# A change to a kernel

A Trainium2 kernel in raw Bass. Each change is traced through the code before it is run; then its result is given, and at the end why.

## The inputs

From the reference program:

~~~python
kernel_name = 'mk_xattn_ffn_d1_seqx_r8_a8bc39'
~~~

The reference program's inputs, by name, type and shape:

~~~text
x: float32 [8, 128, 256]
ctx_2048: float32 [8, 128, 256]
L0_xattn_Wh: float32 [2, 128, 128]
L0_xattn_wg_w: float32 [256, 256]
L0_xattn_wo_w: float32 [256, 256]
L0_xattn_gn_gamma: float32 [256]
L0_xattn_gn_beta: float32 [256]
L0_ffn_gate_w: float32 [64, 256]
L0_ffn_w_gate_up: float32 [64, 352, 256]
L0_ffn_w_down: float32 [64, 256, 176]
L0_ffn_ws_gate_up: float32 [704, 256]
L0_ffn_ws_down: float32 [256, 352]
~~~

## The kernel

This version passes the check below. Parts that the changes do not touch are left out, as marked.

~~~python
import numpy as np
import concourse.bass as bass
from concourse import mybir
from contextlib import ExitStack
B, S, D = 8, 128, 256
N = B * S
H, HD = 2, 128
KD = D // 128
E, F, TOPK = 64, 176, 6
SF = 2 * F
FC = 88
LN_EPS, GN_EPS, TOP_EPS = 1e-5, 1e-3, 1e-20
MAXE = N // 128
BLK = MAXE + 1
COLS = (MAXE - 1) * E
EXTRA = (N * TOPK) // 128
TILES = E + EXTRA
ROW = 272
F1, F2 = 128, F - 128
UG = 64
GUW = 2 * F1 + UG + F2
WROW = KD * GUW + D
R = 16
U = R
GRP = 8
XR = 8
YR = 8
NACC = 4
MC = 4
MW = B * D // MC
LOOK_X, LOOK_R = XR - 1, 3
ZROWS = 8
STEPS = B + 5
P_BANK, V_BANK, SCORE = (2, 3, 6, 7), (4, 5, 0, 2), (3, 6)
X_BANK, W_BANK = (0, 1, 0, 1), (0, 3, 0, 3)
HALF = 4 * S
def program(nc, x, ctxT, Wh, wg, wo, gam, bet, gw, wa, wb, wsg, wsd, cst, out):
    f32, i32, u32 = mybir.dt.float32, mybir.dt.int32, mybir.dt.uint32
    ALU, ACT, AX = mybir.AluOpType, mybir.ActivationFunctionType, mybir.AxisListType
    xs = nc.dram_tensor("x_slots", [E * N, ROW], f32).ap()
    xm = xs[0:128 * E, :].rearrange("(r e) c -> r e c", e=E)
    acc = [out] + [nc.dram_tensor(f"acc_{j}", [N + 128, D], f32).ap() for j in range(1, NACC)]
    lst_d = nc.dram_tensor("tile_list", [128, 2], i32).ap()
    with ExitStack() as ctx:
        def sb(name, shape, dt=f32):
            return ctx.enter_context(nc.sbuf_tensor(name, shape, dt))
        def sem(name):
            return ctx.enter_context(nc.semaphore(name))
        X = sb("X", [128, B, D])
        CT = sb("CT", [128, H, N])
        XN = sb("XN", [128, B, D])
        XNT = sb("XNT", [128, KD, N])
        PT = sb("PT", [128, H, N])
        HX = sb("HX", [128, B, ROW])
        HN, HID, HE, HW = HX[:, :, 0:D], HX[:, :, D], HX[:, :, D + 1:D + 1 + TOPK], HX[:, :, D + 1 + TOPK:D + 1 + 2 * TOPK]
        VXG = sb("VXG", [128, XR * ROW])
        V = VXG[:, 0:H * B * HD].rearrange("p (h b e) -> p h b e", h=H, b=B)
        XG = VXG[:, :].rearrange("p (g c) -> p g c", g=XR)
        XO = HX
        HT = CT
        WR = XN[:, :, :].rearrange("p b d -> p (b d)").rearrange("p (k n) -> p k n", k=KD)
        SH = XNT[:, :, :].rearrange("p k n -> p (k n)").rearrange("p (b d) -> p b d", b=B)
        YN = PT[:, :, :].rearrange("p h n -> p (h n)").rearrange("p (b d) -> p b d", b=B)
        WH3 = sb("WH3", [128, 3 * H * HD])
        WH, WHT, WW = (WH3[:, j * H * HD:(j + 1) * H * HD].rearrange("p (h e) -> p h e", h=H) for j in range(3))
        WGT = sb("WGT", [128, KD, D])
        WOT = sb("WOT", [128, KD, D])
        GWT = sb("GWT", [128, KD, E])
        WSG = sb("WSG", [128, KD, 2 * SF])
        WSD = sb("WSD", [FC, SF // FC, D])
        GAM = sb("GAM", [128, KD])
        BET = sb("BET", [128, KD])
        CST = sb("CST", [128, 512])
        IDN, TRI, MASK = CST[:, 0:128], CST[:, 128:256], CST[:, 256:512]
        ONE = sb("ONE", [128, 128])
        IOE = sb("IOE", [128, BLK * E])
        THR = sb("THR", [128, COLS])
        RANKS = sb("RANKS", [128, BLK * E])
        SPARE = sb("SPARE", [128, 3])
        PM64 = sb("PM64", [128, 1])
        PMIN = sb("PMIN", [128, 1])
        ZERO = sb("ZERO", [128, 512])
        PID = sb("PID", [128, B], i32)
        SHARE = sb("SHARE", [128, 4, TOPK])
        WT = sb("WT", [128, 4])
        SLOT = sb("SLOT", [128, B, TOPK], i32)
        ATB = sb("ATB", [128, 3 * H * S])
        AT, AT0, AT1 = (ATB[:, j * H * S:(j + 1) * H * S].rearrange("p (h s) -> p h s", h=H) for j in range(3))
        VAL = ATB[:, 0:BLK * E]
        DMP = WH3[:, 0:BLK * E]
        NHALF = sb("NHALF", [128, 1])
# ... lines 92 to 94 left out
        STG = sb("STG", [128, B, 6])
        MVG = sb("MVG", [128, B, 2])
        VE1 = sb("VE1", [128, B])
        VEG = sb("VEG", [128, B])
        VE2 = sb("VE2", [128, 1])
        RSG = sb("RSG", [128, B])
        NBG = sb("NBG", [128, B])
# ... lines 102 to 104 left out
        ZG = sb("ZG", [128, 2, KD, 128])
        ZT = sb("ZT", [128, 2, KD, 128])
        NM = sb("NM", [128, 1])
        EX = sb("EX", [128, E])
        ZS = sb("ZS", [128, 1])
        TOP = sb("TOP", [128, 8])
        IDX = sb("IDX", [128, 8], u32)
        TS = sb("TS", [128, 1])
        TD = sb("TD", [128, 1])
        RT = sb("RT", [128, 1])
        OH = sb("OH", [128, 2, TOPK, E])
        XI = OH[:, :, :, :].rearrange("p n j e -> p (n j e)")[:, 0:BLK * E]
        SEL = sb("SEL", [128, TOPK, E])
        RK = sb("RK", [128, TOPK])
        M = sb("M", [128, 2, E])
        MS = sb("MS", [128, B + 1, E])
        WARM = sb("WARM", [128, 1])
        SEX = sb("SEX", [128, SF])
        SSG = sb("SSG", [128, SF])
        SAC = sb("SAC", [128, SF])
        SACT = sb("SACT", [FC, SF // FC, 128])
        OVF = sb("OVF", [128, COLS])
        PRE = sb("PRE", [128, COLS])
        LE = sb("LE", [128, COLS])
        CNT = sb("CNT", [128, 1])
        LST = sb("LST", [128, 2], i32)
        XIR = sb("XIR", [128, U], i32)
        TT = sb("TT", [1, 2], i32)
        LROW = sb("LROW", [1, 256], i32)
        IDR = sb("IDR", [128, U], i32)
        YS = YN
        XT = sb("XT", [128, 2, KD, 128])
        SG = sb("SG", [128, 2, 2, 128])
        AC = sb("AC", [128, 2, 2, 128])
        WA = sb("WA", [128, R * WROW])
        WB = sb("WB", [128, R * D])
        SUM = [X[:, :, :].rearrange("p b d -> p (b d)"), CT[:, :, :].rearrange("p h n -> p (h n)"),
               XN[:, :, :].rearrange("p b d -> p (b d)"), XNT[:, :, :].rearrange("p k n -> p (k n)")]
        ZROW = WA[:, (R - 3) * WROW:(R - 3) * WROW + ZROWS * ROW]
        RANK, ZB, WO, STB, LOGIT, GATE, UP, SDB = range(8)
        PS = ctx.enter_context(nc.psum_tensor("PS", [128, 8, 512], f32))
# ... lines 146 to 152 left out
        s_lg, s_nm, s_ex, s_m, s_rk, s_slot = (sem(n) for n in ("s_lg", "s_nm", "s_ex", "s_m", "s_rk", "s_slot"))
        s_sgu, s_sex, s_sact, s_st, s_stc, s_sd, s_shc = (
            sem(n) for n in ("s_sgu", "s_sex", "s_sact", "s_st", "s_stc", "s_sd", "s_shc"))
        s_v1, s_r1, s_vg, s_rg, s_nb, s_yn, s_v2, s_r2 = (
            sem(n) for n in ("s_v1", "s_r1", "s_vg", "s_rg", "s_nb", "s_yn", "s_v2", "s_r2"))
        s_cnt, s_list, s_lstd, s_lrow = sem("s_cnt"), sem("s_list"), sem("s_lstd"), sem("s_lrow")
        s_tsc, s_ost, s_share = sem("s_tsc"), sem("s_ost"), sem("s_share")
        s_xi, s_xinit, s_wbz = sem("s_xi"), sem("s_xinit"), sem("s_wbz")
        s_dve = sem("s_dve")
        s_w = [sem(f"s_w{u}") for u in range(GRP)]
        s_g = [sem(f"s_g{u}") for u in range(XR)]
        s_og = [sem(f"s_og{u}") for u in range(XR)]
        s_acc = [sem(f"s_acc{u}") for u in range(NACC)]
        s_id, s_xr, s_xt2, s_gate, s_gu, s_sg, s_act, s_d, s_y = (
            sem(n) for n in ("m_id", "m_xr", "m_xt", "m_gate", "m_gu", "m_sg", "m_act", "m_d", "m_y"))
# ... lines 168 to 170 left out
        block = ctx.enter_context(nc.Block())
        def late_tiles(eng, T, tile, t=E):
            with eng.If(T > t):
                tile(t // U, t % U)
                if t + 1 < TILES - 1:
                    late_tiles(eng, T, tile, t + 1)
        def sums_of(j):
            return acc[j][0:N, :].rearrange("(p r) d -> p (r d)", p=128)
        def scattered(eng, T, j):
            eng.wait_ge(s_acc[j], (T + (NACC - 1 - j)) // NACC * 16)
        def sums_in(eng, j, landed):
            for c in range(MC):
                eng.dma_start(SUM[j][:, c * MW:(c + 1) * MW], sums_of(j)[:, c * MW:(c + 1) * MW]).then_inc(landed[c], 16)
        def ge(eng, s, v):
            if not isinstance(v, int) or v > 0:
                eng.wait_ge(s, v)
        def rows_loaded(eng, i, w):
            if isinstance(i, int) and i * U + w >= E:
                eng.wait_ge(s_og[w % XR], i * (16 * U // XR) + (16 * (w // XR + 1) - 16 * E // XR))
            else:
                eng.wait_ge(s_g[w % XR], i * (16 * U // XR) + 16 * (w // XR + 1))
        def slot_rows(i, w):
            return (XO if isinstance(i, int) and i * U + w >= E else XG)[:, w % XR, :]
        def heads_of(b):
            return PS[:, 4 + b // 2, (b % 2) * D:(b % 2 + 1) * D]
        @block.sync
        def _(sp):
            def x_in(half):
                sp.dma_start(X[:, 4 * half:4 * half + 4, :], x[:, 4 * half:4 * half + 4, :]).then_inc(ld[f"x{half}"], 16)
            def ctx_in(half):
                cols = slice(half * HALF, (half + 1) * HALF)
                sp.dma_start(CT[:, :, cols], ctxT[:, :, cols]).then_inc(ld[f"ctx{half}"], 16)
# ... lines 203 to 222 left out
            def shared_out(s):
                sp.wait_ge(s_shc, s + 1)
                sp.dma_start(acc[1][s * S:(s + 1) * S, :], SH[:, s, :]).then_inc(s_ost, 16)
            def load(u, e):
                big, rest = ((wa[e], wb[e]) if isinstance(e, int) else
                             (wa[bass.ds(e, 1)].rearrange("o p n -> (o p) n"), wb[bass.ds(e, 1)].rearrange("o p n -> (o p) n")))
                sp.dma_start(WA[:, u * WROW:(u + 1) * WROW], big).then_inc(s_w[u % GRP], 16)
                sp.dma_start(WB[0:F2, u * D:(u + 1) * D], rest).then_inc(s_w[u % GRP], 16)
            def load_next(i, u, e):
                sp.wait_ge(s_d, i * U + (u - R + 1))
                sp.sem_inc(s_sp)
                sp.wait_ge(s_w[u % GRP], i * (32 * U // GRP) + 32 * (u // GRP))
                sp.sem_inc(s_sp)
                load(u, e)
# ... lines 237 to 242 left out
            for j in range(2, NACC):
                sp.dma_start(acc[j].rearrange("(p r) d -> p r d", p=128),
                             ZERO[:, 0:D].unsqueeze(1).to_broadcast([128, BLK, D])).then_inc(s_init, 16)
            for i in range(B + 2):
                if i < B:
                    sp.wait_ge(s_x2, i + 1)
                    sp.dma_start(out[i * S:(i + 1) * S, :], X[:, i, :]).then_inc(s_ost, 16)
                if i >= 5:
                    shared_out(i - 5)
            sp.wait_ge(s_list, 1)
            sp.dma_start(lst_d, LST[:]).then_inc(s_lstd, 16)
            shared_out(B - 3)
            for s in range(B - 2, B):
                shared_out(s)
            sp.wait_ge(s_lstd, 16)
            sp.dma_start(LROW[:], lst_d.rearrange("(o t) c -> o (t c)", o=1)).then_inc(s_lrow, 16)
            T = sp.value_load(TT[0:1, 0:1], min_val=E, max_val=TILES - 1)
            sp.wait_ge(s_lrow, 16)
            with sp.Fori(1, E // U) as i:
                for u in range(U):
                    load_next(i, u, i * U + u)
            def load_late(i, u):
                e = sp.value_load(LROW[0:1, bass.ds(i * (2 * U) + (2 * u + 1), 1)], min_val=0, max_val=E - 1)
                load_next(i, u, e)
            load_late(E // U, 0)
            late_tiles(sp, T, lambda i, u: load_late(i + (u + 1) // U, (u + 1) % U))
            for j, landed in ((2, s_sum2), (3, s_sum3), (0, s_sum0), (1, s_sum1)):
                scattered(sp, T, j)
                sums_in(sp, j, landed)
            dst = out[0:N, :].rearrange("(p r) d -> p (r d)", p=128)
            for c in range(MC):
# ... lines 274 to 277 left out
        def _(pool):
            nc.gpsimd.memset(ZERO[:], 0.0).then_inc(s_init, 2)
            nc.gpsimd.memset(ONE[:], 1.0)
            nc.gpsimd.memset(MS[:, 0, :], 0.0)
            nc.gpsimd.memset(NHALF[:], -0.5)
            nc.gpsimd.memset(HX[:, :, D + 1 + 2 * TOPK:ROW], 0.0)
            nc.gpsimd.iota(PID[:], [[S, B]], base=0, channel_multiplier=1)
            nc.gpsimd.iota(RANKS[:], [[128, BLK], [0, E]], base=0, channel_multiplier=1,
                           allow_small_or_imprecise_dtypes=True)
# ... lines 287 to 306 left out
            def group_scale(g):
                c = slice(2 * g, 2 * g + 2)
                pool.wait_ge(s_vg, g + 1)
                nc.gpsimd.tensor_tensor(RSG[:, c], VEG[:, c], minus_half[:, 0:2], ALU.pow).then_inc(s_rg, 1)
            group_scale(0)
            for i in range(B + 2):
# ... lines 313 to 315 left out
                for j in range(TOPK):
                    if j == 2 and i == 2:
                        group_scale(3)
                    if j == 2 and i < B:
                        pool.wait_ge(s_v2, i + 1)
                        ge(pool, s_h, i)
                        nc.gpsimd.tensor_tensor(RS2[:], VE2[:], NHALF[:], ALU.pow).then_inc(s_r2, 1)
                    if 0 <= k:
                        if j == 0:
                            if k == 0:
                                pool.wait_ge(s_xinit, 17)
                            pool.wait_ge(s_slot, k + 1)
                        pool.indirect_dma_start(xs, bass.IndirectOffsetOnAxis(ap=SLOT[:, k, j:j + 1], axis=0),
                                                HX[:, k, :], None).then_inc(s_tsc, 16)
            def gather(i, w):
                t = i * U
                pool.wait_ge(s_xi, t + (w - E + 1))
                if t + w >= E + XR:
                    pool.wait_ge(s_act, t + (w - XR + 1))
                pool.sem_inc(s_turn)
                pool.indirect_dma_start(XO[:, w % XR, :].bitcast(i32), None, xs.bitcast(i32),
                                        bass.IndirectOffsetOnAxis(ap=XIR[:, w % U:w % U + 1], axis=0)).then_inc(s_og[w % XR], 16)
            def step(i, u):
                t = i * U
                if isinstance(i, int) and i == 0 and u == 0:
                    pool.wait_ge(s_init, 3 + NACC * 16)
                    pool.wait_ge(s_ost, 32 * B)
                if isinstance(i, int) and i == E // U - 1 and u % 2 == 0:
                    gather(E // U, u // 2)
                pool.wait_ge(s_id, t + (u + 1))
                pool.sem_inc(s_turn)
                pool.wait_ge(s_y, t + (u + 1))
                ge(pool, s_acc[u % NACC], i * (16 * U // NACC) + 16 * (u // NACC))
                pool.sem_inc(s_turn)
                pool.indirect_dma_start(acc[u % NACC],
                                        bass.IndirectOffsetOnAxis(ap=IDR[:, u:u + 1], axis=0),
                                        YS[:, u % YR, :], None, compute_op=ALU.add).then_inc(s_acc[u % NACC], 16)
            for u in range(U):
                step(0, u)
            with pool.Fori(1, E // U - 1) as i:
                for u in range(U):
                    step(i, u)
            for u in range(U):
                step(E // U - 1, u)
            pool.wait_ge(s_list, 1)
            T = pool.value_load(TT[0:1, 0:1], min_val=E, max_val=TILES - 1)
            def late_step(i, u):
                step(i, u)
                if i * U + u + XR < TILES + LOOK_R:
                    with pool.If(T > i * U + (u + XR - LOOK_R)):
                        gather(i, u + XR)
# ... lines 367 to 370 left out
        def _(act):
            def product(j):
                act.wait_ge(s_p, j + 1)
                nc.scalar.copy(PT[:, j % 2, (j // 2) * HALF:(j // 2 + 1) * HALF], PS[:, P_BANK[j], :]).then_inc(s_pc, 1)
            def value(g):
                act.wait_ge(s_v, g + 1)
                nc.scalar.copy(V[:, :, 2 * g:2 * g + 2, :],
                               PS[:, V_BANK[g], :].rearrange("p (h b e) -> p h b e", h=H, b=2)).then_inc(s_vc, 1)
            def relu_gate(g):
                act.wait_ge(s_wr, g + 1)
                nc.scalar.activation(WR[:, g % 2, (g // 2) * HALF:(g // 2 + 1) * HALF], PS[:, W_BANK[g], :],
                                     ACT.Relu).then_inc(s_wrc, 1)
            def normalise(b):
                act.wait_ge(s_nb, b // 2 + 1)
                nc.scalar.activation(YN[:, b, :], heads_of(b), ACT.Identity,
                                     bias=NBG[:, b:b + 1], scale=RSG[:, b:b + 1]).then_inc(s_yn, 1)
            def affine(b):
                act.wait_ge(s_zt, b + 1)
                ge(act, s_z, b - 1)
                for k in range(KD):
                    last = nc.scalar.activation(ZG[:, b % 2, k, :], PS[:, ZB, k * 128:(k + 1) * 128], ACT.Identity,
                                                bias=BET[:, k:k + 1], scale=GAM[:, k:k + 1])
                last.then_inc(s_zg, 1)
            act.wait_ge(s_wt, 1)
            nc.scalar.copy(WHT, PS[:, 0, 0:256].rearrange("p (h e) -> p h e", h=H)).then_inc(s_wtc, 1)
            act.wait_ge(s_ww, 1)
            nc.scalar.copy(WW, PS[:, 1, 0:256].rearrange("p (h e) -> p h e", h=H)).then_inc(s_wwc, 1)
            for j in range(2):
                product(j)
# ... lines 400 to 415 left out
            for i in range(STEPS):
# ... lines 417 to 421 left out
                if 0 <= i - 4 < B:
                    s = i - 4
                    act.wait_ge(s_st, s + 1)
                    ge(act, s_sd, s)
                    nc.scalar.copy(SACT[:], PS[0:FC, STB, :].rearrange("p (c n) -> p c n", c=SF // FC)).then_inc(s_stc, 1)
                if 0 <= i - 5 < B:
                    s = i - 5
                    act.wait_ge(s_sd, s + 1)
                    nc.scalar.copy(SH[:, s, :], PS[:, SDB, 0:D]).then_inc(s_shc, 1)
                if 0 <= i - 1 < B:
                    r = i - 1
# ... lines 433 to 451 left out
                if i in (2, 3):
                    normalise(2 * i)
                    normalise(2 * i + 1)
            def x_load(w, e):
                rows = xm[:, e, :] if isinstance(e, int) else xm[:, bass.ds(e, 1), :].rearrange("r o c -> r (o c)")
                act.dma_start(XG[:, w % XR, :], rows).then_inc(s_g[w % XR], 16)
            def rows_in(t, w):
                ge(act, s_xr, t + (w + 1))
                ge(act, s_gu, t + (w - 1))
                nc.scalar.copy(XT[:, w % 2, :, :],
                               PS[:, w % 2, 0:256].rearrange("p (k n) -> p k n", k=KD)).then_inc(s_xt2, 1)
            def silu(t, w):
                act.wait_ge(s_gate, t + (w + 1))
                ge(act, s_act, t + (w - 1))
                nc.scalar.activation(SG[:, w % 2, 0, :], PS[:, 2 + w % 2, 0:128], ACT.Silu)
                nc.scalar.activation(SG[0:F2, w % 2, 1, :], PS[0:F2, 2 + w % 2, 128:256], ACT.Silu).then_inc(s_sg, 1)
            def step(i, u):
                t = i * U
                silu(t, u + 1)
                w = u + LOOK_X
                if not isinstance(i, int) or t + w < E:
                    ge(act, s_act, t + (w - XR + 1))
                    act.sem_inc(s_xturn)
                    x_load(w, t + w)
                finish_step(i, u)
            def late_step(i, u):
                silu(i * U, u + 1)
                finish_step(i, u)
            def finish_step(i, u):
                t = i * U
                rows_in(t, u + LOOK_R)
                act.wait_ge(s_d, t + (u + 1))
                n = u - YR
                ge(act, s_acc[n % NACC], i * (16 * U // NACC) + 16 * (n // NACC + 1))
                act.wait_ge(s_share, t + (u + 1))
                nc.scalar.activation(YS[:, u % YR, :], PS[:, 6 + u % 2, 0:D], ACT.Copy,
                                     scale=WT[:, u % 4:u % 4 + 1]).then_inc(s_y, 1)
            act.wait_ge(s_tsc, 16 * TOPK * B)
            for w in range(LOOK_X):
                x_load(w, w)
            rows_in(0, 0)
            rows_in(0, 1)
            silu(0, 0)
            rows_in(0, 2)
            for u in range(U):
# ... lines 497 to 503 left out
            T = act.value_load(TT[0:1, 0:1], min_val=E, max_val=TILES - 1)
            late_tiles(act, T, late_step)
        @block.vector
        def _(dve):
            count = [0]
            def tick(ins):
                count[0] += 1
                ins.then_inc(s_dve, 1)
                return count[0]
            def need(n):
                dve.wait_ge(s_dve, n)
            def link(ins):
                need(tick(ins))
            v = nc.vector
            def x_stats(half):
                c = slice(4 * half, 4 * half + 4)
                dve.wait_ge(ld[f"x{half}"], 16)
                for b in range(4 * half, 4 * half + 4):
                    n = tick(v.bn_stats(ST1[:, b, :], X[:, b, :]))
                need(n)
                for b in range(4 * half, 4 * half + 4):
                    n = tick(v.bn_aggr(MV1[:, b, :], ST1[:, b, :]))
                need(n)
                v.tensor_scalar(VE1[:, c], MV1[:, c, 1], LN_EPS, None, ALU.add).then_inc(s_v1, 1)
# ... lines 528 to 547 left out
            def group_stats(g):
                c = slice(2 * g, 2 * g + 2)
                dve.wait_ge(s_o, g + 1)
                for b in (2 * g, 2 * g + 1):
                    n = tick(v.bn_stats(STG[:, b, :], heads_of(b)))
                need(n)
                for b in (2 * g, 2 * g + 1):
                    n = tick(v.bn_aggr(MVG[:, b, :], STG[:, b, :]))
                need(n)
                v.tensor_scalar(VEG[:, c], MVG[:, c, 1], GN_EPS, None, ALU.add).then_inc(s_vg, 1)
            def group_bias(g):
                c = slice(2 * g, 2 * g + 2)
                dve.wait_ge(s_rg, g + 1)
                v.scalar_tensor_tensor(NBG[:, c], MVG[:, c, 0], -1.0, RSG[:, c], ALU.mult, ALU.mult).then_inc(s_nb, 1)
            def h_rows(b):
                dve.wait_ge(s_r2, b + 1)
                v.tensor_scalar(HN[:, b, :], X[:, b, :], MV2[:, 0:1], RS2[:, 0:1],
                                ALU.subtract, ALU.mult).then_inc(s_h, 1)
            def list_tiles():
                dve.wait_ge(s_cnt, 1)
                link(v.tensor_tensor(OVF[:].rearrange("p (k e) -> p k e", e=E),
                                     PS[:, LOGIT, 0:E].unsqueeze(1).to_broadcast([128, MAXE - 1, E]),
                                     THR[:].rearrange("p (k e) -> p k e", e=E), ALU.is_gt))
                link(v.tensor_tensor_scan(PRE[:], OVF[:], ZERO[:, 0:COLS], 0.0, ALU.add, ALU.add))
                link(v.tensor_scalar(LE[:], PRE[:], PM64[:, 0:1], 0.0, ALU.is_le, ALU.add, accum_out=CNT[:, 0:1]))
                link(v.tensor_tensor(CNT[:], CNT[:], PMIN[:], ALU.add))
                link(v.tensor_copy(LST[:, 0:1], CNT[:]))
                v.tensor_scalar(TT[:, 0:1], PRE[0:1, COLS - 1:COLS], float(E), None, ALU.add)
                v.tensor_copy(TT[:, 1:2], PRE[0:1, COLS - 1:COLS])
                v.tensor_scalar(LST[:, 1:2], LST[:, 0:1], E - 1, None, ALU.bitwise_and).then_inc(s_list, 1)
            def mark_rows():
                dve.wait_ge(s_cnt, 1)
                link(v.tensor_tensor(VAL.rearrange("p (k e) -> p k e", e=E),
                                     PS[:, LOGIT, 0:E].unsqueeze(1).to_broadcast([128, BLK, E]),
                                     RANKS[:].rearrange("p (k e) -> p k e", e=E), ALU.is_gt))
                v.tensor_scalar(DMP, VAL, SPARE[:, 1:2], SPARE[:, 0:1], ALU.mult, ALU.add)
            def overflow_rows(part):
                if part == 0:
                    n = tick(v.scalar_tensor_tensor(XI.rearrange("p (k e) -> p k e", e=E),
                                                    RANKS[:].rearrange("p (k e) -> p k e", e=E), float(E),
                                                    IOE[:, 0:E].unsqueeze(1).to_broadcast([128, BLK, E]), ALU.mult, ALU.add))
                elif part == 1:
                    n = tick(v.scalar_tensor_tensor(XI, XI, SPARE[:, 2:3], VAL, ALU.subtract, ALU.mult))
                else:
                    n = tick(v.tensor_scalar(XI, XI, SPARE[:, 2:3], None, ALU.add))
                return n
# ... lines 594 to 597 left out
            for i in range(STEPS):
# ... lines 599 to 607 left out
                if k is not None:
                    dve.wait_ge(s_rk, k + 1)
                    sel = tick(v.tensor_tensor(SEL[:], OH[:, k % 2, :, :],
                                               PS[:, RANK, 0:E].unsqueeze(1).to_broadcast([128, TOPK, E]), ALU.mult))
                    need(sel)
                    link(v.tensor_reduce(RK[:], SEL[:], AX.X, ALU.add))
                    v.scalar_tensor_tensor(SLOT[:, k, :], RK[:], float(E), HE[:, k, :],
                                           ALU.mult, ALU.add).then_inc(s_slot, 1)
                if i < 3:
                    group_stats(1 + i)
                if r is not None:
                    dve.wait_ge(s_lg, r + 1)
                    v.tensor_reduce(NM[:], PS[:, LOGIT, 0:E], AX.X, ALU.max, negate=True).then_inc(s_nm, 1)
                if b is not None:
                    dve.wait_ge(s_wo, b + 1)
                    v.tensor_tensor(X[:, b, :], PS[:, WO, 0:D], X[:, b, :], ALU.add).then_inc(s_x2, 1)
                if r is not None:
                    dve.wait_ge(s_ex, r + 1)
# ... lines 626 to 636 left out
                if r is not None:
                    need(idx)
                    idf = tick(v.tensor_copy(HE[:, r, :], IDX[:, 0:TOPK]))
                    need(ts)
                    td = tick(v.scalar_tensor_tensor(TD[:], ZS[:], TOP_EPS, TS[:], ALU.mult, ALU.add))
                if b is not None:
                    need(mv)
                    v.tensor_scalar(VE2[:], MV2[:, 1:2], LN_EPS, None, ALU.add).then_inc(s_v2, 1)
                if r is not None:
                    need(idf)
                    oh = tick(v.tensor_tensor(OH[:, r % 2, :, :], IOE[:, 0:E].unsqueeze(1).to_broadcast([128, TOPK, E]),
                                              HE[:, r, :].unsqueeze(2).to_broadcast([128, TOPK, E]), ALU.is_equal))
                    need(td)
                    rt = tick(v.reciprocal(RT[:], TD[:]))
                    need(oh)
# ... lines 652 to 655 left out
                    need(m)
                    v.tensor_tensor(MS[:, r + 1, :], MS[:, r, :], M[:, r % 2, :], ALU.add).then_inc(s_m, 1)
                if i == 0:
                    group_bias(1)
# ... lines 660 to 672 left out
            def rows_to(t, w, col, src):
                c = slice(col, col + 1) if isinstance(col, int) else bass.ds(col, 1)
                v.scalar_tensor_tensor(IDR[:, w % U:w % U + 1], src[:, D:D + 1].bitcast(i32), VAL[:, c], DMP[:, c],
                                       ALU.mult, ALU.add).then_inc(s_id, 1)
                ge(dve, s_y, t + (w - 3))
                v.scalar_tensor_tensor(SHARE[:, w % 4, :], src[:, D + 1:D + 1 + TOPK], IOE[:, c],
                                       src[:, D + 1 + TOPK:D + 1 + 2 * TOPK], ALU.is_equal, ALU.mult,
                                       accum_out=WT[:, w % 4:w % 4 + 1]).then_inc(s_share, 1)
            def hidden(t, w):
                dve.wait_ge(s_sg, t + (w + 1))
                dve.wait_ge(s_gu, t + (w + 1))
                ge(dve, s_d, t + (w - 1))
                v.tensor_tensor(AC[:, w % 2, 0, :], SG[:, w % 2, 0, :], PS[:, 4 + w % 2, 0:128], ALU.mult)
                v.tensor_tensor(AC[0:F2, w % 2, 1, :], SG[0:F2, w % 2, 1, :], PS[UG:UG + F2, 2 + w % 2, 128:256],
                                ALU.mult).then_inc(s_act, 1)
            def overflow_index(i, w):
                col = dve.value_load(LROW[0:1, bass.ds(i * (2 * U) + 2 * w, 1)], min_val=0, max_val=BLK * E - 1)
                v.tensor_copy(XIR[:, w % U:w % U + 1], XI[:, bass.ds(col, 1)]).then_inc(s_xi, 1)
            def step(i, u):
                t = i * U
                w = u + 1
                if isinstance(i, int) and i * U + w >= E:
                    col = dve.value_load(LROW[0:1, bass.ds(i * (2 * U) + 2 * w, 1)], min_val=0, max_val=BLK * E - 1)
                else:
                    col = t + w
                rows_loaded(dve, i, w)
                ge(dve, s_acc[w % NACC], i * (16 * U // NACC) + 16 * ((w - U) // NACC + 1))
                src = slot_rows(i, w)
                rows_to(t, w, col, src)
                hidden(t, w)
                if isinstance(i, int) and i >= E // U:
                    overflow_index(i, u + XR)
            dve.wait_ge(s_g[0], 16)
            rows_to(0, 0, 0, XG[:, 0, :])
            hidden(0, 0)
            for u in range(U):
                step(0, u)
                if u in (4, 6, 8):
                    need(overflow_rows((u - 4) // 2))
            with dve.Fori(1, E // U - 1) as i:
                for u in range(U):
                    step(i, u)
            dve.wait_ge(s_lrow, 16)
            for u in range(U - 1):
                step(E // U - 1, u)
                if u < XR:
                    overflow_index(0, E + u)
            dve.wait_ge(s_list, 1)
            T = dve.value_load(TT[0:1, 0:1], min_val=E, max_val=TILES - 1)
            step(E // U - 1, U - 1)
            late_tiles(dve, T, step)
            def total(j, k, c):
                cols = slice(c * MW, (c + 1) * MW)
                return v.tensor_tensor(SUM[j][:, cols], SUM[j][:, cols], SUM[k][:, cols], ALU.add)
# ... lines 727 to 739 left out
        def _(pe):
            mm, tr = nc.tensor.matmul, nc.tensor.transpose
            def x_rows(g):
                pe.wait_ge(s_xn, 2 * g + 2)
                if g >= 2:
                    pe.wait_ge(s_xta, g - 1)
                for k in range(KD):
                    for b in range(2):
                        last = tr(PS[:, X_BANK[g], (k * 2 + b) * 128:(k * 2 + b + 1) * 128],
                                  XN[:, 2 * g + b, k * 128:(k + 1) * 128], IDN)
                last.then_inc(s_xt, 1)
            def warm(n):
                mm(PS[:, 7, 0:n], ZERO[:, 0:128], ZERO[:, 0:n], start=True, stop=True)
            def product(j):
                mm(PS[:, P_BANK[j], :], WW[:, j % 2, :], CT[:, j % 2, (j // 2) * HALF:(j // 2 + 1) * HALF],
                   start=True, stop=True).then_inc(s_p, 1)
            def value(g):
                for h in range(H):
                    for b in range(2):
                        last = mm(PS[:, V_BANK[g], (h * 2 + b) * 128:(h * 2 + b + 1) * 128],
                                  CT[:, h, (2 * g + b) * S:(2 * g + b + 1) * S], WH[:, h, :], start=True, stop=True)
                last.then_inc(s_v, 1)
            def scores(half):
                for h in range(H):
                    for b in range(4 * half, 4 * half + 4):
                        last = mm(PS[:, SCORE[h], 0:S], PT[:, h, b * S:(b + 1) * S],
                                  XNT[:, h, b * S:(b + 1) * S], start=(b == 0), stop=(b == B - 1))
                return last
            def gate(g):
                if g >= 2:
                    pe.wait_ge(s_wrc, g - 1)
                for k in range(KD):
                    last = mm(PS[:, W_BANK[g], :], WGT[:, k, (g % 2) * 128:(g % 2 + 1) * 128],
                              XNT[:, k, (g // 2) * HALF:(g // 2 + 1) * HALF], start=(k == 0), stop=(k == KD - 1))
                last.then_inc(s_wr, 1)
            def attend(g):
                for h in range(H):
                    last = mm(PS[:, 4 + g, :].rearrange("p (b h e) -> p b h e", b=2, h=H)[:, :, h, :], AT[:, h, :],
                              V[:, h, 2 * g:2 * g + 2, :], start=True, stop=True)
                last.then_inc(s_o, 1)
            def z_rows(b):
                pe.wait_ge(s_yn, b + 1)
                ge(pe, s_zg, b)
                for k in range(KD):
                    last = tr(PS[:, ZB, k * 128:(k + 1) * 128], YN[:, b, k * 128:(k + 1) * 128], IDN)
                last.then_inc(s_zt, 1)
            pe.wait_ge(s_init, 2)
            warm(512)
            pe.wait_ge(ld["wh"], 16)
            pe.wait_ge(ld["idn"], 16)
# ... lines 790 to 828 left out
            for i in range(STEPS):
# ... lines 830 to 892 left out
                if 0 <= i - 4 < B:
                    s = i - 4
                    if s == 0:
                        pe.wait_ge(ld["wsd"], 16)
                        pe.wait_ge(s_yn, B)
                    pe.wait_ge(s_stc, s + 1)
                    ge(pe, s_shc, s)
                    for c in range(SF // FC):
                        last = mm(PS[:, SDB, 0:D], SACT[:, c, :], WSD[:, c, :], start=(c == 0), stop=(c == SF // FC - 1))
                    last.then_inc(s_sd, 1)
            def rows(i, w):
                t = i * U
                rows_loaded(pe, i, w)
                ge(pe, s_xt2, t + (w - 1))
                for k in range(KD):
                    last = tr(PS[:, w % 2, k * 128:(k + 1) * 128], slot_rows(i, w)[:, k * 128:(k + 1) * 128], IDN)
                last.then_inc(s_xr, 1)
            def gate_up(i, w):
                t = i * U
                pe.wait_ge(s_w[w % GRP], i * (32 * U // GRP) + 32 * (w // GRP + 1))
                pe.wait_ge(s_xt2, t + (w + 1))
                ge(pe, s_act, t + (w - 1))
                for c, (at, n) in enumerate(((0, F1), (F1, UG + F2), (F1 + UG + F2, F1))):
                    for k in range(KD):
                        base = w % R * WROW + k * GUW + at
                        last = mm(PS[0:n, (4 if c == 2 else 2) + w % 2, c % 2 * 128:(c % 2 + 1) * 128], WA[:, base:base + n], XT[:, w % 2, k, :],
                                  start=(k == 0), stop=(k == KD - 1))
                    if c == 1:
                        last.then_inc(s_gate, 1)
                last.then_inc(s_gu, 1)
            def step(i, u):
                t = i * U
                gate_up(i, u + 1)
                rows(i, u + LOOK_R)
                pe.wait_ge(s_act, t + (u + 1))
                ge(pe, s_y, t + (u - 1))
                mm(PS[:, 6 + u % 2, 0:D], AC[:, u % 2, 0, :], WA[:, u * WROW + KD * GUW:(u + 1) * WROW], start=True, stop=False)
                mm(PS[:, 6 + u % 2, 0:D], AC[:, u % 2, 1, :], WB[:, u * D:(u + 1) * D],
                   start=False, stop=True).then_inc(s_d, 1)
            pe.wait_ge(s_sact, B)
            for f in range(3):
                mm(PS[:, 2, :], ZERO[:, 0:128], ZERO[:], start=True, stop=True)
            rows(0, 0)
            rows(0, 1)
            gate_up(0, 0)
            rows(0, 2)
            pe.wait_ge(s_list, 1)
            T = pe.value_load(TT[0:1, 0:1], min_val=E, max_val=TILES - 1)
# ... lines 941 to 948 left out
def shape_constants():
    f = np.float32
    gam = (1.0 - 2.0 ** (-5.0 - np.arange(H, dtype=f))).astype(f)
    idx = np.arange(S, dtype=f)
    expo = idx[None, :] - idx[:, None]
    d = np.where(expo[None] <= 0, gam[:, None, None] ** expo[None], f(0)).astype(f)
    d = (d / np.sqrt(d.sum(axis=-1, dtype=f))[:, None, :]).astype(f)
    mask_t = d.transpose(2, 0, 1).reshape(S, H * S)
    tri = np.triu(np.ones((128, 128), f), 1)
    return np.ascontiguousarray(np.concatenate([np.eye(128, dtype=f), tri, mask_t], axis=1), dtype=f)
def kernel(**inputs):
# ... lines 960 to 985 left out
    args = [nc.dram_tensor("in_" + k, v.shape, f32, kind="ExternalInput").ap() for k, v in arrays.items()]
    out = nc.dram_tensor("out_rows", (N + 128, D), f32, kind="ExternalOutput").ap()
# ... lines 988 to 991 left out
~~~

## The check

Each version is built for the chip and then run in the instruction-level simulator with its race detector on. The run must end, and the outputs must be finite and agree with the reference within bounds. A version can fail by a data race, a semaphore race, a deadlock, NaN or inf, wrong values, a read of memory that it has not written, or a refusal by the build. The simulator fills memory that was never written with NaN and refuses most reads of bytes that still belong to an earlier tile.

## Change 1, to the kernel above

~~~diff
--- before.py
+++ after.py
@@ -29,6 +29,7 @@
 MC = 4
 MW = B * D // MC
 LOOK_X, LOOK_R = XR - 1, 3
+SORTED = B - 2
 ZROWS = 8
 STEPS = B + 5
 P_BANK, V_BANK, SCORE = (2, 3, 6, 7), (4, 5, 0, 2), (3, 6)
@@ -109,6 +110,8 @@
         ZS = sb("ZS", [128, 1])
         TOP = sb("TOP", [128, 8])
         IDX = sb("IDX", [128, 8], u32)
+        HP = sb("HP", [128, 8])
+        HS = sb("HS", [128, 2, 8])
         TS = sb("TS", [128, 1])
         TD = sb("TD", [128, 1])
         RT = sb("RT", [128, 1])
@@ -157,6 +160,7 @@
             sem(n) for n in ("s_v1", "s_r1", "s_vg", "s_rg", "s_nb", "s_yn", "s_v2", "s_r2"))
         s_cnt, s_list, s_lstd, s_lrow = sem("s_cnt"), sem("s_list"), sem("s_lstd"), sem("s_lrow")
         s_tsc, s_ost, s_share = sem("s_tsc"), sem("s_ost"), sem("s_share")
+        s_pos = [sem(f"s_pos{p}") for p in range(TOPK)]
         s_xi, s_xinit, s_wbz = sem("s_xi"), sem("s_xinit"), sem("s_wbz")
         s_dve = sem("s_dve")
         s_w = [sem(f"s_w{u}") for u in range(GRP)]
@@ -176,8 +180,20 @@
                     late_tiles(eng, T, tile, t + 1)
         def sums_of(j):
             return acc[j][0:N, :].rearrange("(p r) d -> p (r d)", p=128)
-        def scattered(eng, T, j):
-            eng.wait_ge(s_acc[j], (T + (NACC - 1 - j)) // NACC * 16)
+        def home(t):
+            return t % NACC if t < E else t % 2
+        def on_home(t):
+            return t // NACC if t < E else E // NACC + (t - E) // 2
+        def tile_landed(eng, i, n):
+            if not isinstance(i, int):
+                ge(eng, s_acc[n % NACC], i * (16 * U // NACC) + 16 * (n // NACC + 1))
+            elif i * U + n >= 0:
+                eng.wait_ge(s_acc[home(i * U + n)], 16 * (on_home(i * U + n) + 1))
+        def scattered(eng, K, j):
+            if j < 2:
+                eng.wait_ge(s_acc[j], (K + (1 - j + 2 * (E // NACC))) // 2 * 16)
+            else:
+                eng.wait_ge(s_acc[j], 16 * (E // NACC))
         def sums_in(eng, j, landed):
             for c in range(MC):
                 eng.dma_start(SUM[j][:, c * MW:(c + 1) * MW], sums_of(j)[:, c * MW:(c + 1) * MW]).then_inc(landed[c], 16)
@@ -249,14 +265,26 @@
                     sp.dma_start(out[i * S:(i + 1) * S, :], X[:, i, :]).then_inc(s_ost, 16)
                 if i >= 5:
                     shared_out(i - 5)
+            def x_first(t):
+                if t < TOPK:
+                    sp.wait_ge(s_pos[TOPK - 1 - t], 32)
+                sp.dma_start(XG[:, t, :], xm[:, t, :]).then_inc(s_g[t], 16)
+            sp.wait_ge(s_tsc, 16 * TOPK * SORTED)
+            x_first(0)
+            shared_out(B - 3)
+            x_first(1)
             sp.wait_ge(s_list, 1)
             sp.dma_start(lst_d, LST[:]).then_inc(s_lstd, 16)
-            shared_out(B - 3)
-            for s in range(B - 2, B):
-                shared_out(s)
+            x_first(2)
+            x_first(3)
+            shared_out(B - 2)
+            for t in range(4, LOOK_X):
+                x_first(t)
+            shared_out(B - 1)
             sp.wait_ge(s_lstd, 16)
             sp.dma_start(LROW[:], lst_d.rearrange("(o t) c -> o (t c)", o=1)).then_inc(s_lrow, 16)
             T = sp.value_load(TT[0:1, 0:1], min_val=E, max_val=TILES - 1)
+            K = sp.value_load(TT[0:1, 1:2], min_val=0, max_val=TILES - 1 - E)
             sp.wait_ge(s_lrow, 16)
             with sp.Fori(1, E // U) as i:
                 for u in range(U):
@@ -267,7 +295,7 @@
             load_late(E // U, 0)
             late_tiles(sp, T, lambda i, u: load_late(i + (u + 1) // U, (u + 1) % U))
             for j, landed in ((2, s_sum2), (3, s_sum3), (0, s_sum0), (1, s_sum1)):
-                scattered(sp, T, j)
+                scattered(sp, K, j)
                 sums_in(sp, j, landed)
             dst = out[0:N, :].rearrange("(p r) d -> p (r d)", p=128)
             for c in range(MC):
@@ -280,6 +308,7 @@
             nc.gpsimd.memset(ONE[:], 1.0)
             nc.gpsimd.memset(MS[:, 0, :], 0.0)
             nc.gpsimd.memset(NHALF[:], -0.5)
+            nc.gpsimd.memset(HP[:], -1.0)
             nc.gpsimd.memset(HX[:, :, D + 1 + 2 * TOPK:ROW], 0.0)
             nc.gpsimd.iota(PID[:], [[S, B]], base=0, channel_multiplier=1)
             nc.gpsimd.iota(RANKS[:], [[128, BLK], [0, E]], base=0, channel_multiplier=1,
@@ -320,13 +349,25 @@
                         pool.wait_ge(s_v2, i + 1)
                         ge(pool, s_h, i)
                         nc.gpsimd.tensor_tensor(RS2[:], VE2[:], NHALF[:], ALU.pow).then_inc(s_r2, 1)
-                    if 0 <= k:
+                    if 0 <= k < SORTED:
                         if j == 0:
                             if k == 0:
                                 pool.wait_ge(s_xinit, 17)
                             pool.wait_ge(s_slot, k + 1)
                         pool.indirect_dma_start(xs, bass.IndirectOffsetOnAxis(ap=SLOT[:, k, j:j + 1], axis=0),
                                                 HX[:, k, :], None).then_inc(s_tsc, 16)
+            def sorted_rows(k, p):
+                pool.indirect_dma_start(xs, bass.IndirectOffsetOnAxis(ap=SLOT[:, k, p:p + 1], axis=0),
+                                        HX[:, k, :], None).then_inc(s_pos[p], 16)
+            pool.wait_ge(s_slot, B - 1)
+            for p in range(TOPK - 1, 1, -1):
+                sorted_rows(B - 2, p)
+            pool.wait_ge(s_slot, B)
+            for p in range(TOPK - 1, 1, -1):
+                sorted_rows(B - 1, p)
+            for p in range(1, -1, -1):
+                sorted_rows(B - 2, p)
+                sorted_rows(B - 1, p)
             def gather(i, w):
                 t = i * U
                 pool.wait_ge(s_xi, t + (w - E + 1))
@@ -340,16 +381,25 @@
                 if isinstance(i, int) and i == 0 and u == 0:
                     pool.wait_ge(s_init, 3 + NACC * 16)
                     pool.wait_ge(s_ost, 32 * B)
-                if isinstance(i, int) and i == E // U - 1 and u % 2 == 0:
-                    gather(E // U, u // 2)
+                if isinstance(i, int) and i == 0 and u == U - XR:
+                    pool.wait_ge(s_tsc, 16 * TOPK * SORTED)
+                    for p in range(TOPK):
+                        pool.wait_ge(s_pos[p], 32)
+                if isinstance(i, int) and i == 0 and u >= U - XR:
+                    gather(E // U, u - (U - XR))
                 pool.wait_ge(s_id, t + (u + 1))
                 pool.sem_inc(s_turn)
                 pool.wait_ge(s_y, t + (u + 1))
-                ge(pool, s_acc[u % NACC], i * (16 * U // NACC) + 16 * (u // NACC))
+                if isinstance(i, int):
+                    j = home(t + u)
+                    ge(pool, s_acc[j], 16 * on_home(t + u))
+                else:
+                    j = u % NACC
+                    ge(pool, s_acc[j], i * (16 * U // NACC) + 16 * (u // NACC))
                 pool.sem_inc(s_turn)
-                pool.indirect_dma_start(acc[u % NACC],
+                pool.indirect_dma_start(acc[j],
                                         bass.IndirectOffsetOnAxis(ap=IDR[:, u:u + 1], axis=0),
-                                        YS[:, u % YR, :], None, compute_op=ALU.add).then_inc(s_acc[u % NACC], 16)
+                                        YS[:, u % YR, :], None, compute_op=ALU.add).then_inc(s_acc[j], 16)
             for u in range(U):
                 step(0, u)
             with pool.Fori(1, E // U - 1) as i:
@@ -391,6 +441,11 @@
                     last = nc.scalar.activation(ZG[:, b % 2, k, :], PS[:, ZB, k * 128:(k + 1) * 128], ACT.Identity,
                                                 bias=BET[:, k:k + 1], scale=GAM[:, k:k + 1])
                 last.then_inc(s_zg, 1)
+            def rows_in(t, w):
+                ge(act, s_xr, t + (w + 1))
+                ge(act, s_gu, t + (w - 1))
+                nc.scalar.copy(XT[:, w % 2, :, :],
+                               PS[:, w % 2, 0:256].rearrange("p (k n) -> p k n", k=KD)).then_inc(s_xt2, 1)
             act.wait_ge(s_wt, 1)
             nc.scalar.copy(WHT, PS[:, 0, 0:256].rearrange("p (h e) -> p h e", h=H)).then_inc(s_wtc, 1)
             act.wait_ge(s_ww, 1)
@@ -426,6 +481,9 @@
                     nc.scalar.copy(SACT[:], PS[0:FC, STB, :].rearrange("p (c n) -> p c n", c=SF // FC)).then_inc(s_stc, 1)
                 if 0 <= i - 5 < B:
                     s = i - 5
+                    if s == B - 1:
+                        rows_in(0, 0)
+                        rows_in(0, 1)
                     act.wait_ge(s_sd, s + 1)
                     nc.scalar.copy(SH[:, s, :], PS[:, SDB, 0:D]).then_inc(s_shc, 1)
                 if 0 <= i - 1 < B:
@@ -455,11 +513,6 @@
             def x_load(w, e):
                 rows = xm[:, e, :] if isinstance(e, int) else xm[:, bass.ds(e, 1), :].rearrange("r o c -> r (o c)")
                 act.dma_start(XG[:, w % XR, :], rows).then_inc(s_g[w % XR], 16)
-            def rows_in(t, w):
-                ge(act, s_xr, t + (w + 1))
-                ge(act, s_gu, t + (w - 1))
-                nc.scalar.copy(XT[:, w % 2, :, :],
-                               PS[:, w % 2, 0:256].rearrange("p (k n) -> p k n", k=KD)).then_inc(s_xt2, 1)
             def silu(t, w):
                 act.wait_ge(s_gate, t + (w + 1))
                 ge(act, s_act, t + (w - 1))
@@ -469,6 +522,10 @@
                 t = i * U
                 silu(t, u + 1)
                 w = u + LOOK_X
+                if isinstance(i, int) and t + u == 0:
+                    act.wait_ge(s_tsc, 16 * TOPK * SORTED)
+                    for p in range(TOPK):
+                        act.wait_ge(s_pos[p], 32)
                 if not isinstance(i, int) or t + w < E:
                     ge(act, s_act, t + (w - XR + 1))
                     act.sem_inc(s_xturn)
@@ -481,16 +538,10 @@
                 t = i * U
                 rows_in(t, u + LOOK_R)
                 act.wait_ge(s_d, t + (u + 1))
-                n = u - YR
-                ge(act, s_acc[n % NACC], i * (16 * U // NACC) + 16 * (n // NACC + 1))
+                tile_landed(act, i, u - YR)
                 act.wait_ge(s_share, t + (u + 1))
                 nc.scalar.activation(YS[:, u % YR, :], PS[:, 6 + u % 2, 0:D], ACT.Copy,
                                      scale=WT[:, u % 4:u % 4 + 1]).then_inc(s_y, 1)
-            act.wait_ge(s_tsc, 16 * TOPK * B)
-            for w in range(LOOK_X):
-                x_load(w, w)
-            rows_in(0, 0)
-            rows_in(0, 1)
             silu(0, 0)
             rows_in(0, 2)
             for u in range(U):
@@ -611,7 +662,8 @@
                                                PS[:, RANK, 0:E].unsqueeze(1).to_broadcast([128, TOPK, E]), ALU.mult))
                     need(sel)
                     link(v.tensor_reduce(RK[:], SEL[:], AX.X, ALU.add))
-                    v.scalar_tensor_tensor(SLOT[:, k, :], RK[:], float(E), HE[:, k, :],
+                    v.scalar_tensor_tensor(SLOT[:, k, :], RK[:], float(E),
+                                           HE[:, k, :] if k < SORTED else HS[:, k % 2, 0:TOPK],
                                            ALU.mult, ALU.add).then_inc(s_slot, 1)
                 if i < 3:
                     group_stats(1 + i)
@@ -637,6 +689,8 @@
                 if r is not None:
                     need(idx)
                     idf = tick(v.tensor_copy(HE[:, r, :], IDX[:, 0:TOPK]))
+                    if r >= SORTED:
+                        idf = tick(v.tensor_copy(HP[:, 0:TOPK], IDX[:, 0:TOPK]))
                     need(ts)
                     td = tick(v.scalar_tensor_tensor(TD[:], ZS[:], TOP_EPS, TS[:], ALU.mult, ALU.add))
                 if b is not None:
@@ -644,8 +698,12 @@
                     v.tensor_scalar(VE2[:], MV2[:, 1:2], LN_EPS, None, ALU.add).then_inc(s_v2, 1)
                 if r is not None:
                     need(idf)
+                    chosen = HE[:, r, :]
+                    if r >= SORTED:
+                        chosen = HS[:, r % 2, 0:TOPK]
+                        link(v.max(HS[:, r % 2, :], HP[:]))
                     oh = tick(v.tensor_tensor(OH[:, r % 2, :, :], IOE[:, 0:E].unsqueeze(1).to_broadcast([128, TOPK, E]),
-                                              HE[:, r, :].unsqueeze(2).to_broadcast([128, TOPK, E]), ALU.is_equal))
+                                              chosen.unsqueeze(2).to_broadcast([128, TOPK, E]), ALU.is_equal))
                     need(td)
                     rt = tick(v.reciprocal(RT[:], TD[:]))
                     need(oh)
@@ -696,7 +754,7 @@
                 else:
                     col = t + w
                 rows_loaded(dve, i, w)
-                ge(dve, s_acc[w % NACC], i * (16 * U // NACC) + 16 * ((w - U) // NACC + 1))
+                tile_landed(dve, i, w - U)
                 src = slot_rows(i, w)
                 rows_to(t, w, col, src)
                 hidden(t, w)
@@ -707,16 +765,17 @@
             hidden(0, 0)
             for u in range(U):
                 step(0, u)
-                if u in (4, 6, 8):
-                    need(overflow_rows((u - 4) // 2))
+                if u in (2, 4, 6):
+                    need(overflow_rows((u - 2) // 2))
+                if u == U - XR - 1:
+                    dve.wait_ge(s_lrow, 16)
+                if u >= U - XR - 1 and u < U - 1:
+                    overflow_index(0, E + u - (U - XR - 1))
             with dve.Fori(1, E // U - 1) as i:
                 for u in range(U):
                     step(i, u)
-            dve.wait_ge(s_lrow, 16)
             for u in range(U - 1):
                 step(E // U - 1, u)
-                if u < XR:
-                    overflow_index(0, E + u)
             dve.wait_ge(s_list, 1)
             T = dve.value_load(TT[0:1, 0:1], min_val=E, max_val=TILES - 1)
             step(E // U - 1, U - 1)
@@ -783,6 +842,13 @@
                 for k in range(KD):
                     last = tr(PS[:, ZB, k * 128:(k + 1) * 128], YN[:, b, k * 128:(k + 1) * 128], IDN)
                 last.then_inc(s_zt, 1)
+            def rows(i, w):
+                t = i * U
+                rows_loaded(pe, i, w)
+                ge(pe, s_xt2, t + (w - 1))
+                for k in range(KD):
+                    last = tr(PS[:, w % 2, k * 128:(k + 1) * 128], slot_rows(i, w)[:, k * 128:(k + 1) * 128], IDN)
+                last.then_inc(s_xr, 1)
             pe.wait_ge(s_init, 2)
             warm(512)
             pe.wait_ge(ld["wh"], 16)
@@ -895,18 +961,14 @@
                     if s == 0:
                         pe.wait_ge(ld["wsd"], 16)
                         pe.wait_ge(s_yn, B)
+                    if s == B - 1:
+                        rows(0, 0)
+                        rows(0, 1)
                     pe.wait_ge(s_stc, s + 1)
                     ge(pe, s_shc, s)
                     for c in range(SF // FC):
                         last = mm(PS[:, SDB, 0:D], SACT[:, c, :], WSD[:, c, :], start=(c == 0), stop=(c == SF // FC - 1))
                     last.then_inc(s_sd, 1)
-            def rows(i, w):
-                t = i * U
-                rows_loaded(pe, i, w)
-                ge(pe, s_xt2, t + (w - 1))
-                for k in range(KD):
-                    last = tr(PS[:, w % 2, k * 128:(k + 1) * 128], slot_rows(i, w)[:, k * 128:(k + 1) * 128], IDN)
-                last.then_inc(s_xr, 1)
             def gate_up(i, w):
                 t = i * U
                 pe.wait_ge(s_w[w % GRP], i * (32 * U // GRP) + 32 * (w // GRP + 1))
@@ -929,11 +991,6 @@
                 mm(PS[:, 6 + u % 2, 0:D], AC[:, u % 2, 0, :], WA[:, u * WROW + KD * GUW:(u + 1) * WROW], start=True, stop=False)
                 mm(PS[:, 6 + u % 2, 0:D], AC[:, u % 2, 1, :], WB[:, u * D:(u + 1) * D],
                    start=False, stop=True).then_inc(s_d, 1)
-            pe.wait_ge(s_sact, B)
-            for f in range(3):
-                mm(PS[:, 2, :], ZERO[:, 0:128], ZERO[:], start=True, stop=True)
-            rows(0, 0)
-            rows(0, 1)
             gate_up(0, 0)
             rows(0, 2)
             pe.wait_ge(s_list, 1)
~~~

### Trace

1. Diff in order.
   - `SORTED = 6`; new SBUF `HP` [128,8] and `HS` [128,2,8]; six semaphores `s_pos`.
   - `home`, `on_home`, `tile_landed`, `scattered`: late tiles use only `acc[0]` and `acc[1]`.
   - SP: `x_first(t)` loads `XG` 0 to 6, woven among the shared outputs; `K` is read from `TT`.
   - Pool: memset of `HP`; blocks 6 and 7 are scattered after the loop by position; overflow gathers move to tiles 8 to 15; `acc[j]` is chosen by `home`.
   - ACT: `rows_in(0,0)` and `rows_in(0,1)` go before the last `SH` copy; the first seven loads leave; new waits precede load 7.
   - DVE: sorted ids for blocks 6 and 7; overflow index moved early.
   - PE: `rows(0,0)` and `rows(0,1)` (banks 0 and 1) go before the last shared matmul; the `s_sact` wait and three filler matmuls leave.

2. Sizes: B=8, N=1024, MAXE=8, BLK=9, E=64, EXTRA=48, TILES=112. `HP` and `HS` add 96 bytes per partition; the large tiles add to about 200 KB, several KiB below 208 KiB. `XI` needs 9·64=576 of `OH`'s 768 columns.

3. Who writes `HP`? Pool fills it with -1; DVE writes columns 0:6 only for r=6 and 7. The memset precedes `group_scale` in Pool's program, and DVE waits on `s_rg` in `group_bias` well before r=6. `idf` becomes the later tick, so `need(idf)` covers both `HE` and `HP`. Then `link(v.max(HS[:, r % 2, :], HP[:]))` waits for its own completion, so the r=7 rewrite of `HP` follows the r=6 read. Eight fp32 values go in and eight come out, in SBUF: legal.

4. Does sorting break the pairing of slots? `OH` compares against `chosen`, which is `HS[:, r%2]`; `SEL` and `RK` therefore give ranks in sorted order, and `SLOT` adds `HS[:, k % 2, 0:TOPK]`: k=6 reads buffer 0, k=7 buffer 1. The row still carries `HE` with its matching `HW`, and `WT` matches by equality, so their order is free. Values agree.

5. Can `x_first(t)` read a row before its scatter? Six distinct ids in descending order: position p has 5-p smaller ids below it, so its id is at least 5-p. Expert t therefore occurs only at positions 5-t and above.
   - t=0 waits `s_pos[5]` ≥ 32; t=1 adds `s_pos[4]`; t=5 adds `s_pos[0]`; t=6 follows all of them on the same SP stream.
   - Blocks 0 to 5 are covered by `s_tsc` ≥ 16·6·6 = 576, the full total.
   - Each `s_pos` gets two DMAs of 16, and 32 is full. The Trainium skill's DMA page says only the full count means landed; no partial count is used.
   Remaining in-flight scatters have larger expert ids and hit other rows of `xs`. Initialisation is ordered by Pool's `s_xinit` wait before its first scatter.

6. `XG` overlays `V`. PE's reads of `V` lead through `s_o`, DVE, `s_slot` 8, Pool and `s_pos` to SP, so `x_first(0)` follows them. Load 7 on ACT waits for `s_tsc` and all `s_pos`. `s_g[0]` gets its second increment from ACT only after `s_act` 1, which needs DVE past its wait on the first. The change of queue opens no hole.

7. PSUM banks 0 and 1 are `RANK` and `ZB`. Is DVE done with `RANK` for k=7? `rows(0,0)` waits `s_g[0]` ≥ 16, hence `s_pos[5]`, hence `s_slot` 8, which DVE raises after `need(sel)`. `ZB`'s last reader, the `affine` of block 7, feeds the same chain through X and the router. No collision with either.

8. Removed PE waits: `s_sact` ≥ 8 protected banks 5 and 6. The `SAC` transpose for s=7 precedes `s_st` 8; its wait is in left-out lines, but ACT's `s_stc` 8 depends on that transpose. PE still executes `pe.wait_ge(s_stc, s + 1)` before `gate_up`. Bank 3 is closed by that wait. Bank 7 is first rewritten at tile 1, behind `s_act` 2, behind ACT's `silu`, itself after the `SH` copy. Bank 4's last readers, `mark_rows` and `list_tiles`, are called in left-out lines.

9. Deadlock near the end of the router loop? PE at i=11 waits for `s_g[0]` and `s_g[1]`. SP needs `s_pos[5]`, `s_pos[4]` and `s_shc` 6. The latter is ACT at i=10, from PE at i=9. Pool needs `s_slot` 8; the rank matmul for k=7 is in left-out PE lines, but Pool's own loop length B+2 puts k=7 at i=9. ACT's copy for `s_stc` 8 is at i=11 and its `rows_in` at i=12, after PE's transposes. Nothing loops back.

10. Early gathers: DVE runs `overflow_rows` parts at u=2, 4, 6, each with `need`; at u=7 it waits `s_lrow`, then does `overflow_index(0,64)`; at u=14, index 71. Pool's step u=8 gathers w=0 behind `s_xi` ≥ 1, and u=15 gathers w=7 behind 8. DVE's u=7 handles tile 8 and needs `s_y` 5, which needs no scatter beyond those already allowed; ACT's tile 8 needs only tile 0 landed. `s_lrow` needs `shared_out(7)`, after PE's last shared matmul and independent of this.

11. The gathers overwrite `HX`. Pool first waits `s_tsc` 576 and every `s_pos` 32, so scatter sources are finished; DVE's reads of `HE` precede `s_xi` in its stream. `XI`'s write precedes the index reads by the `need` at u=6. First use of slot 0: i=3, w=16 gives 96+48-128 = 16 on `s_og[0]`, matching one gather.

12. Accumulator arithmetic: tile 60 → acc 0, count 15. Tile 64 → acc 0, 16+0; tile 65 → acc 1, 16; tile 66 → acc 0, 17. Pool waits 16·`on_home` before each scatter, so same-buffer accumulates are serial, as the DMA page's warning on accumulating DMAs demands. `tile_landed`: ACT tile 72 waits tile 64 with 16·17 = 272; DVE at tile 16 waits tile 0 with 16; symbolic i keeps the old formula.

13. `scattered`: K=0 gives 33//2=16 for j=0 and 32//2=16 for j=1; K=3 gives 18 and 17, matching tiles 64, 66 and 65. Buffers 2 and 3 stop at 16 scatters, 256. Can their earlier sums overwrite live data? They fill `XN` and `XNT`; `SH` outputs were awaited by Pool's `s_ost` ≥ 256 before the first scatter. `K` is read after SP's `s_list` wait, and `TT[:, 1:2]` is written before the instruction raising `s_list`.

14. The riskiest access is `x_first(t)` reading `xs` while later positions still scatter; `sp.wait_ge(s_pos[TOPK - 1 - t], 32)` with the descending sort closes it. The remaining doubt is in left-out loop lines and in how finely concurrent scatter addresses are compared. No fault follows from the printed lines, so the forecast is a pass.

Verdict before the run: it passes the check (chance of passing: 79 in 100).

### Result

The version passed the check. It also gave the right result on a Trainium2 chip.

## Why change 1 passed

A near version failed with a data race:

~~~text
RaceCondition: Single-core race (core 0)
WRITE(XIR) without proper synchronization with prior op READ(XIR) that updates s_og7 to 16, but this WRITE only waited on s_og7 >= 0.
Prior Instruction I-2178 :  PL DMACopy out=[dt.int32@HX_set+1904:[[2176, 128], [1, 272]]] in=[dt.int32@x_slots_set:[[272, 65536], [1, 272]], dt.int32@XIR_set+7:[[16, 128], [1, 1]], R[Pool_last_index_2176]] queue=qPoolDynamic mode=Copy oob_is_err=True cce_op=AluOpType.bypass single_packet=False ant_dge_precooked=False  update:S[s_og7]+=16
Current Instruction I-5946 : DVE TensorCopy out=[dt.int32@XIR_set+7:[[16, 128], [1, 1]]] in=[dt.float32@OH_set:R[DVE_tmp_5949][[768, 128], [1, 1]]]  update:S[s_xi]++1
~~~

From that version to this one:

~~~diff
--- before.py
+++ after.py
@@ -190,7 +190,7 @@
             elif i * U + n >= 0:
                 eng.wait_ge(s_acc[home(i * U + n)], 16 * (on_home(i * U + n) + 1))
-        def scattered(eng, T, j):
+        def scattered(eng, K, j):
             if j < 2:
-                eng.wait_ge(s_acc[j], (T + (1 - j)) // 2 * 16 - 16 * (E // 2 - E // NACC))
+                eng.wait_ge(s_acc[j], (K + (1 - j + 2 * (E // NACC))) // 2 * 16)
             else:
                 eng.wait_ge(s_acc[j], 16 * (E // NACC))
@@ -285,4 +285,5 @@
             sp.dma_start(LROW[:], lst_d.rearrange("(o t) c -> o (t c)", o=1)).then_inc(s_lrow, 16)
             T = sp.value_load(TT[0:1, 0:1], min_val=E, max_val=TILES - 1)
+            K = sp.value_load(TT[0:1, 1:2], min_val=0, max_val=TILES - 1 - E)
             sp.wait_ge(s_lrow, 16)
             with sp.Fori(1, E // U) as i:
@@ -295,5 +296,5 @@
             late_tiles(sp, T, lambda i, u: load_late(i + (u + 1) // U, (u + 1) % U))
             for j, landed in ((2, s_sum2), (3, s_sum3), (0, s_sum0), (1, s_sum1)):
-                scattered(sp, T, j)
+                scattered(sp, K, j)
                 sums_in(sp, j, landed)
             dst = out[0:N, :].rearrange("(p r) d -> p (r d)", p=128)
@@ -771,5 +772,4 @@
                 if u >= U - XR - 1 and u < U - 1:
                     overflow_index(0, E + u - (U - XR - 1))
-            overflow_index(0, E + XR - 1)
             with dve.Fori(1, E // U - 1) as i:
                 for u in range(U):
~~~

The tightest place is the early overflow index. In DVE's first pass, `overflow_index(0, E + u - (U - XR - 1))` runs under `if u >= U - XR - 1 and u < U - 1:`, so u=7 to 14 write indices 64 to 71, `XIR` columns 0 to 7, once each. Pool's gather for tile 71 waits `s_xi` ≥ 8 and then reads column 7.

The near version adds `overflow_index(0, E + XR - 1)` after the loop: index 71 again, column 7. I-5946 is that write (`XIR_set+7`). I-2178 is the gather that reads the same column into `HX_set+1904` (7·272). DVE had waited only for `s_og7` ≥ 0. The rule, from the message, is that the rewrite of a DMA's index column must be ordered after that DMA's completion.

Here column 7 is next written for tile 87, after `rows_loaded` for tile 71 waited `s_og[7]` ≥ 16. The duplicate would also lift `s_xi` to 9, so the gather of tile 72 could pass before column 8 is written (not run). The two `scattered` formulas give equal counts, since T = K + 64.

The trace in hindsight. The forecast was right. Step 10 decided the index count: "index 71" at u=14, so columns 0 to 7 are each written once, and the gathers wait `s_xi` 1 to 8; both recount correctly. Steps 10 and 11 order each index before its gather but never ask when a column may be rewritten, which is the hazard that the near version met. Step 14 ranks `x_first(t)` as riskiest; its proof in step 5 recounts correctly. Step 8 on bank 4, step 9 on the rank matmul and step 7 in part rested on left-out lines. For this program and the check's inputs, the result settles those doubts, and the address granularity that step 14 left open, as far as the race detector looks.

To carry over. When index writes for indirect DMAs move earlier, count the writes per index column over the whole loop and its tail, and check that each rewrite follows a wait on the completion of the DMA that read the column. Check too that the counting semaphore gets exactly one increment per index.
